# A change to a kernel

A Trainium2 kernel in raw Bass. Each change is traced through the code before it is run; then its result is given, and at the end why.

## The inputs

From the reference program:

~~~python
kernel_name = 'mk_cond_seq_d1_seqx_r8_391b67'
~~~

The reference program's inputs, by name, type and shape:

~~~text
x: float32 [128, 32, 128]
cond_1024: float32 [128, 128]
L0_cond_W_ada: float32 [128, 768]
L0_cond_b_ada: float32 [768]
L0_cond_Wq: float32 [128, 128]
L0_cond_bq: float32 [128]
L0_cond_Wk: float32 [128, 128]
L0_cond_bk: float32 [128]
L0_cond_Wv: float32 [128, 128]
L0_cond_bv: float32 [128]
L0_cond_Wo: float32 [128, 128]
L0_cond_bo: float32 [128]
L0_cond_W1: float32 [128, 512]
L0_cond_b1: float32 [512]
L0_cond_W2: float32 [512, 128]
L0_cond_b2: float32 [128]
~~~

## The kernel

This version passes the check below. Lines that stand in the diff are not repeated here, as marked.

~~~python
from contextlib import ExitStack
import concourse.bass as bass
from concourse import mybir
F32 = mybir.dt.float32
ALU = mybir.AluOpType
ACT = mybir.ActivationFunctionType
AX = mybir.AxisListType
class Step:
    def __init__(self, pair, parity):
        self.pair, self.parity = pair, parity
        self.t = pair * 2 + parity
    def plus(self, d):
        parity = (self.parity + d) % 2
        return Step(self.pair + (self.parity + d - parity) // 2, parity)
def dit_block(nc, x, cond, W_ada, b_ada, Wq, bq, Wk, bk, Wv, bv, Wo, bo, W1, b1, W2, b2, out):
    B, N, D = x.shape
    P = 128
    HD = 8
    H = D // HD
    Q4 = 4
    HQ = H // Q4
    FF = W1.shape[1]
    FC = FF // P
    GROUPS = B // Q4
    SB = 4
    T = SB * P
    NS = GROUPS // SB
    BS = SB * Q4
    VW = HD + 1
    EPS = 1e-05
    SCALE = float(1.0 / (HD ** 0.5))
    KINC = 16 * HQ
    FREE = 1
    assert N == 32 and D == P and B % (Q4 * SB) == 0 and NS % 2 == 0
    with ExitStack() as ctx:
        def sb(name, shape):
            return ctx.enter_context(nc.sbuf_tensor(name, shape, F32))
        def pb(name):
            return ctx.enter_context(nc.psum_tensor(name, [P, T], F32))
        def sem(name):
            return ctx.enter_context(nc.semaphore(name))
        x_sb = sb("x_sb", [P, NS * T])
        wada_sb = sb("wada_sb", [P, 6 * D])
        cond_sb = sb("cond_sb", [B, D])
        condT = sb("condT", [D, B])
        wq_sb, wk_sb, wv_in, wv_sb, wo_sb = (sb(n, [P, D]) for n in ("wq_sb", "wk_sb", "wv_in", "wv_sb", "wo_sb"))
        w1_sb = sb("w1_sb", [P, FF])
        w2_sb = sb("w2_sb", [P, FC * D])
        bias_rows = [sb(f"bias_rows{i}", [P, P]) for i in range(2)]
        NB0, NB1 = 9, 2 + FC
        biasT = sb("biasT", [P, NB0 + NB1])
        ADA_B, Q_B, K_B, V_B, O_B, F2_B, F1_B = 0, 6, 7, 8, NB0, NB0 + 1, NB0 + 2
        kmask = sb("kmask", [P, Q4])
        kbias = sb("kbias", [P, Q4])
        adaT = sb("adaT", [D, 6, B])
# ... lines 56 to 63 stand in the diff
        qT = [sb(f"qT{i}", [P, T]) for i in range(2)]
        kTm = sb("kTm", [P, Q4, T])
        vT = sb("vT", [P, T])
        vx = sb("vx", [P, T])
        kexp = [sb(f"kexp{i}", [P, H, T]) for i in range(2)]
        vexp = [sb(f"vexp{i}", [P, BS, Q4, HQ, VW]) for i in range(2)]
        smax = [sb(f"smax{i}", [P, H]) for i in range(2)]
        sdif = [sb(f"sdif{i}", [P, H * N]) for i in range(2)]
        prob = [sb(f"prob{i}", [P, H * N]) for i in range(2)]
        probT = [sb(f"probT{i}", [P, H * N]) for i in range(2)]
        rsum = [sb(f"rsum{i}", [P, H]) for i in range(2)]
        attn = [sb(f"attn{i}", [P, SB, D]) for i in range(2)]
        attnT = sb("attnT", [P, T])
        zT = sb("zT", [D, T])
        hid = sb("hid", [P, FC, T])
        ps_s = [pb("ps_s0"), pb("ps_s1")]
        ps_p = [pb("ps_p0"), pb("ps_p1")]
        ps_o = [pb("ps_o0"), pb("ps_o1")]
        ps_m = [pb("ps_m0"), pb("ps_m1")]
        ps_ff = [ps_s[0], ps_s[1], ps_o[1], ps_p[1]]
        x_in = [sem(f"x_in{t}") for t in range(NS)]
        (w_ada_in, w_qkv_in, w_late_in) = map(sem, ("w_ada_in", "w_qkv_in", "w_late_in"))
        rows_in = [sem(f"rows_in{i}") for i in range(2)]
        (rows_zero, id_zero, id_ready, consts_ready, vexp_zero, vexp_ones, wv_ready) = map(sem, (
            "rows_zero", "id_zero", "id_ready", "consts_ready", "vexp_zero", "vexp_ones", "wv_ready"))
        kexp_zero = [sem(f"kexp_zero{i}") for i in range(2)]
        (setupT_ready, setupT_copied, ada_ps, ada_ready, kmask_ready, kbias_ready, table_loaded) = map(sem, (
# ... lines 91 to 96 stand in the diff
        kexp_in = [sem(f"kexp_in{i}") for i in range(2)]
        (s_ps, max_ready, dif_ready, prob_ready, probT_ps, probT_ready, o_ps, rsum_ready, attn_ready) = map(sem, (
            "s_ps", "max_ready", "dif_ready", "prob_ready", "probT_ps", "probT_ready", "o_ps", "rsum_ready",
            "attn_ready"))
        (attnT_ps, attnT_ready, wo_ps, z_ready, zT_ps, x2_ready) = map(sem, (
            "attnT_ps", "attnT_ready", "wo_ps", "z_ready", "zT_ps", "x2_ready"))
        (ff_ps, hid_ready, w2_ps, z2_ready, z2T_ps, y_ready, y_out) = map(sem, (
            "ff_ps", "hid_ready", "w2_ps", "z2_ready", "z2T_ps", "y_ready", "y_out"))
        def tokens(t):
            return x_sb[:, bass.ds(t * T, T)]
        def ada(r, t):
# ... lines 108 to 115 stand in the diff
            body(Step(0, 0), True, False)
            with eng.Fori(0, (NS - 2) // 2) as i:
                body(Step(i, 1), False, False)
                body(Step(i + 1, 0), False, False)
            body(Step(NS // 2 - 1, 1), False, True)
        @block.sync
        def _(sp):
            def load_x(t):
                sp.dma_start(x_sb[:, t * T:(t + 1) * T].rearrange("p (g d) -> p g d", g=SB),
                             x[t * BS:(t + 1) * BS].rearrange("(g b) q d -> (b q) g d", g=SB)).then_inc(x_in[t], 16)
            def load_row(i, src, r, n):
                sp.dma_start(bias_rows[i][r:r + n, :], src.rearrange("(r p) -> r p", p=P)).then_inc(rows_in[i], 16)
            load_x(0)
            sp.wait_ge(rows_zero, 2)
            load_row(0, b_ada, ADA_B, 6)
            load_row(0, bk, K_B, 1)
            load_row(0, bq, Q_B, 1)
            sp.dma_start(bias_rows[0][V_B:V_B + 1, :].rearrange("o (h g d) -> o h g d", h=Q4, g=HQ),
                         bv.rearrange("(o g h d) -> o h g d", o=1, g=HQ, h=Q4)).then_inc(rows_in[0], 16)
            load_x(1)
            load_x(2)
            load_row(1, bo, 0, 1)
            load_row(1, b2, 1, 1)
            load_row(1, b1, 2, FC)
            for t in range(3, NS):
                load_x(t)
            def expand_k(s, early=False):
                sp.wait_ge(k_ready, s.t + 1)
                if not early:
                    sp.wait_ge(s_ps, s.t * SB - SB)
                for g in range(HQ):
                    rows = slice(g * Q4 * HD, (g + 1) * Q4 * HD)
                    sp.dma_start(kexp[s.parity][rows, g * Q4:(g + 1) * Q4, :],
                                 kTm[rows, :, :]).then_inc(kexp_in[s.parity], 16)
            for t in range(2):
                sp.wait_ge(kexp_zero[t], 2)
                expand_k(Step(0, t), True)
            with sp.Fori(1, NS // 2) as i:
                expand_k(Step(i, 0))
                expand_k(Step(i, 1))
            with sp.Fori(0, NS) as t:
                sp.wait_ge(y_ready, t + 1 + FREE)
                sp.dma_start(out[bass.ds(t * BS, BS)].rearrange("(g b) q d -> (b q) g d", g=SB),
                             tokens(t).rearrange("p (g d) -> p g d", g=SB)).then_inc(y_out, 16)
            sp.wait_ge(y_out, 16 * NS)
        @block.gpsimd
        def _(pool):
            for i in range(2):
                pool.memset(bias_rows[i][:, :], 0.0).then_inc(rows_zero, 1)
            pool.memset(ident[:, :], 0.0).then_inc(id_zero, 1)
            pool.memset(minus_half[:, :], -0.5).then_inc(consts_ready, 1)
# ... lines 167 to 187 stand in the diff
                pool.wait_ge(consts_ready, 1)
# ... lines 189 to 204 stand in the diff
            pool.wait_ge(vexp_zero, 2)
            for p in range(2):
# ... lines 207 to 218 stand in the diff
                    shift(Step(i, parity), 0)
# ... lines 220 to 241 stand in the diff
                pe.sem_inc(done, FREE)
            def xn_transposes(s, ln):
                pe.wait_ge(xn_ready, s.t + 1 + ln * NS)
                bank = ps_p[0] if ln else ps_m[0]
                for j in range(SB):
                    last = nc.tensor.transpose(bank[:, j * P:(j + 1) * P], xn[s.parity][:, j * P:(j + 1) * P],
                                               ident[:, :])
                last.then_inc(xnT_ps, 1)
            def project(s, w, bank, done):
                nc.tensor.matmul(bank[:, :], w[:, :], hT[s.parity][:, :], start=True, stop=True).then_inc(done, 1)
            def scores(s, j):
                for b in range(Q4):
                    q = slice(j * P + b * N, j * P + (b + 1) * N)
                    last = nc.tensor.matmul(ps_s[j % 2][b * N:(b + 1) * N, :], qT[s.parity][:, q],
                                            kexp[s.parity][:, :, q], start=True, stop=True)
                last.then_inc(s_ps, 1)
            def prob_transposes(j):
                for g in range(HQ):
                    c = slice(g * P, (g + 1) * P)
                    last = nc.tensor.transpose(ps_p[j % 2][:, c], prob[j % 2][:, c], ident[:, :])
                last.then_inc(probT_ps, 1)
            def values(s, j):
                for b in range(Q4):
                    for g in range(HQ):
                        o = g * Q4 * VW
                        last = nc.tensor.matmul(ps_o[j % 2][b * N:(b + 1) * N, o:o + Q4 * VW],
                                                probT[j % 2][:, g * P + b * N:g * P + (b + 1) * N],
                                                vexp[s.parity][:, j * Q4 + b, :, g, :], start=True, stop=True)
                last.then_inc(o_ps, 1)
            pe.wait_ge(id_ready, 1)
            pe.wait_ge(w_ada_in, 32)
            nc.tensor.transpose(ps_m[1][:, 0:P], cond_sb[:, :], ident[:, :]).then_inc(setupT_ready, 1)
            pe.wait_ge(rows_in[0], 16 * 4)
            nc.tensor.transpose(ps_p[0][:, 0:P], bias_rows[0][:, :], ident[:, :]).then_inc(setupT_ready, 1)
            pe.wait_ge(setupT_copied, 1)
            def condition(r, bank):
                nc.tensor.matmul(bank[:, :B], wada_sb[:, r * D:(r + 1) * D], condT[:, :],
                                 start=True, stop=True).then_inc(ada_ps, 1)
            condition(SCALE1, ps_o[0])
            condition(SHIFT1, ps_o[1])
            xn_transposes(Step(0, 0), 0)
            condition(GATE1, ps_s[0])
            condition(SHIFT2, ps_s[1])
            pe.wait_ge(ada_ready, 2)
            condition(SCALE2, ps_o[0])
            condition(GATE2, ps_o[1])
            pe.wait_ge(h_ready, 1)
            pe.wait_ge(w_qkv_in, 48)
            project(Step(0, 0), wk_sb, ps_m[1], k_ps)
            project(Step(0, 0), wq_sb, ps_m[0], q_ps)
            pe.wait_ge(wv_ready, 1)
            pe.wait_ge(q_ready, 1)
            project(Step(0, 0), wv_sb, ps_m[0], v_ps)
            pe.wait_ge(rows_in[1], 16 * 3)
# ... lines 296 to 303 stand in the diff
                    if j == 0:
                        pe.wait_ge(q_ready, s.t + 1)
                        pe.wait_ge(kexp_in[s.parity], (s.pair + 1) * KINC)
                    if not (first and j < 2):
# ... lines 308 to 324 stand in the diff
                        pe.wait_ge(prob_ready, n)
                        if not (first and j < 3):
                            pe.wait_ge(probT_ready, n - 2)
                        prob_transposes((j - 1) % SB)
                    if not (first and j < 2):
# ... lines 330 to 347 stand in the diff
                pe.wait_ge(attn_ready, s.t * SB + SB)
                pe.wait_ge(k_ready, k_read)
                for j in range(SB):
# ... lines 351 to 356 stand in the diff
                pe.wait_ge(v_ready, v_read)
                pe.wait_ge(z_ready, s.t + 1 + FREE)
                for j in range(SB):
                    last = nc.tensor.transpose(ps_m[0][:, j * P:(j + 1) * P], zT[:, j * P:(j + 1) * P], ident[:, :])
                last.then_inc(zT_ps, 1)
            both_phases_loop(pe, attend)
            def up(s, c, first):
                if c == 0:
                    pe.wait_ge(h_ready, s.t + 1 + NS)
                if not first:
                    pe.wait_ge(hid_ready, s.t * FC - FC + c + 1)
                nc.tensor.matmul(ps_ff[c][:, :], w1_sb[:, c * P:(c + 1) * P], hT[s.parity][:, :],
                                 start=True, stop=True).then_inc(ff_ps, 1)
            last_s = Step(NS // 2 - 1, 1)
            s0 = Step(0, 0)
            pe.wait_ge(prob_ready, GROUPS)
            pe.wait_ge(probT_ready, GROUPS - 2)
            prob_transposes(SB - 1)
            pe.wait_ge(probT_ready, GROUPS - 1)
            pe.wait_ge(attn_ready, GROUPS - 3)
            values(last_s, SB - 2)
            xn_transposes(s0, 1)
            pe.wait_ge(probT_ready, GROUPS)
            pe.wait_ge(attn_ready, GROUPS - 2)
            values(last_s, SB - 1)
            pe.wait_ge(dif_ready, GROUPS)
            up(s0, 0, True)
            up(s0, 1, True)
            attn_transposes(last_s, NS)
            up(s0, 2, True)
            out_project(last_s)
            up(s0, 3, True)
            pe.wait_ge(h_scaled, NS + 1)
            xn_transposes(s0.plus(1), 1)
            pe.wait_ge(x2_ready, NS - 1 + FREE)
            branch_transposes(last_s, NS)
            def branch2_transposes(s):
                pe.wait_ge(z2_ready, s.t + 1 + FREE)
                pe.wait_ge(x2_ready, NS + FREE)
                pe.wait_ge(y_ready, s.t + FREE)
                for j in range(SB):
                    last = nc.tensor.transpose(ps_m[0][:, j * P:(j + 1) * P], zT[:, j * P:(j + 1) * P], ident[:, :])
                last.then_inc(z2T_ps, 1)
            def feed(s, first, final):
                if not first:
# ... lines 402 to 414 stand in the diff
            both_phases_loop(pe, feed)
            branch2_transposes(last_s)
        @block.scalar
# ... lines 418 to 442 stand in the diff
                    act.wait_ge(s_ps, s.t * SB - SB)
                with_bias(qT[s.parity][:, :], ps_m[0], Q_B, q_ready)
            def take_v(s, early=False):
                act.wait_ge(v_ps, s.t + 1)
                if not early:
                    act.wait_ge(vx_ready, s.t)
# ... lines 449 to 455 stand in the diff
                                     vx[rows, :].rearrange("k (b g d) -> k b g d", b=BS, g=HQ),
                                     ACT.Copy).then_inc(vexp_ready, 1)
            def exps(n, j, early=False):
                act.wait_ge(dif_ready, n + 1)
                if early:
                    act.wait_ge(table_loaded, 1)
                if not early:
                    act.wait_ge(probT_ps, n - 1)
                nc.scalar.activation(prob[j % 2][:, :], sdif[j % 2][:, :], ACT.Exp, scale=SCALE).then_inc(prob_ready, 1)
            def take_probT(n, j, early=False):
                act.wait_ge(probT_ps, n + 1)
                if not early:
                    act.wait_ge(o_ps, n - 1)
                nc.scalar.activation(probT[j % 2][:, :], ps_p[j % 2][:, :], ACT.Copy).then_inc(probT_ready, 1)
            def gelu(s, c, first):
                act.wait_ge(ff_ps, s.t * FC + c + 1)
                if not first:
                    act.wait_ge(w2_ps, s.t + FREE)
                nc.scalar.activation(hid[:, c, :], ps_ff[c][:, :], ACT.Gelu,
                                     bias=biasT[:, F1_B + c:F1_B + c + 1]).then_inc(hid_ready, 1)
            def take_attnT(t):
                act.wait_ge(attnT_ps, t + 1 + FREE)
                act.wait_ge(wo_ps, t + FREE)
# ... lines 479 to 510 stand in the diff
                if c == 2:
                    take_attnT(NS - 1)
                gelu(s0, c, True)
            def gelus(s, first, final):
                if not first:
                    for c in range(FC):
                        gelu(s, c, False)
# ... lines 518 to 544 stand in the diff
                if ln and not early:
                    dve.wait_ge(ff_ps, s.t * FC - FC)
                elif not early:
                    dve.wait_ge(v_ps, s.t - 1)
                bank = ps_p[0] if ln else ps_m[0]
                nc.vector.tensor_tensor(per_batch(hT[s.parity][:, :]), per_batch(bank[:, :]),
                                        ada(SCALE2 if ln else SCALE1, s.t), ALU.mult).then_inc(h_scaled, 1)
            def v_blocks(s, early=False):
                dve.wait_ge(v_ready, s.t + 1)
                if not early:
                    dve.wait_ge(vexp_ready, s.t * Q4)
                nc.vector.transpose(vx[:, :], vT[:, :]).then_inc(vx_ready, 1)
            def less_max(n, j, early=False):
                heads = ps_s[j % 2][:, :].rearrange("p (h k) -> p h k", h=H)
                dve.wait_ge(s_ps, n + 1)
                if not early:
                    dve.wait_ge(dif_ready, n - 1)
                nc.vector.tensor_reduce(smax[j % 2][:, :], heads, axis=AX.X, op=ALU.max).then_inc(max_ready, 1)
                dve.wait_ge(max_ready, n + 1)
                if not early:
                    dve.wait_ge(prob_ready, n - 1)
                nc.vector.tensor_tensor(sdif[j % 2][:, :].rearrange("p (h k) -> p h k", h=H), heads,
                                        smax[j % 2][:, :].unsqueeze(2).to_broadcast([P, H, N]),
                                        ALU.subtract).then_inc(dif_ready, 1)
            def normalize_heads(s, j, n, early):
                heads = ps_o[j % 2][:, 0:H * VW].rearrange("p (h w) -> p h w", w=VW)
                dve.wait_ge(o_ps, n + 1)
                if not early:
                    dve.wait_ge(attn_ready, n - 1)
                nc.vector.reciprocal(rsum[j % 2][:, :].unsqueeze(2), heads[:, :, HD:VW]).then_inc(rsum_ready, 1)
                dve.wait_ge(rsum_ready, n + 1)
                if j == 0 and not early:
                    dve.wait_ge(attnT_ps, s.t - 1 + FREE)
                nc.vector.tensor_tensor(attn[s.parity][:, j, :].rearrange("p (h d) -> p h d", d=HD),
                                        heads[:, :, 0:HD], rsum[j % 2][:, :].unsqueeze(2).to_broadcast([P, H, HD]),
                                        ALU.mult).then_inc(attn_ready, 1)
            def gate(s, r, bias, bank, ps_done, zT_read, done):
                dve.wait_ge(ps_done, s.t + 1 + FREE)
                dve.wait_ge(zT_read, s.t + FREE)
                nc.vector.scalar_tensor_tensor(per_batch(zT[:, :]), per_batch(bank[:, :]), biasT[:, bias:bias + 1],
                                               ada(r, s.t), ALU.add, ALU.mult).then_inc(done, 1)
            def add_branch(s, ps_done, done):
                dve.wait_ge(ps_done, s.t + 1 + FREE)
                nc.vector.tensor_tensor(tokens(s.t), ps_m[0][:, :], tokens(s.t), ALU.add).then_inc(done, 1)
            for done in (x2_ready, z_ready, z2_ready, y_ready):
                dve.sem_inc(done, FREE)
            def stats_of(t):
                for j in range(SB):
                    group_stats(t, j)
# ... lines 594 to 600 stand in the diff
            dve.wait_ge(setupT_ready, 1)
            nc.vector.tensor_copy(condT[:, :], ps_m[1][:, 0:P]).then_inc(setupT_copied, 1)
            dve.wait_ge(setupT_ready, 2)
            nc.vector.tensor_copy(biasT[:, 0:NB0], ps_p[0][:, 0:NB0]).then_inc(setupT_copied, 1)
            dve.wait_ge(setupT_copied, 2)
            dve.wait_ge(kmask_ready, 1)
            nc.vector.tensor_scalar(kbias[:, :], kmask[:, :], biasT[:, K_B:K_B + 1], None, ALU.mult).then_inc(
                kbias_ready, 1)
            def take_condition(count, r, bank):
                dve.wait_ge(ada_ps, count)
                nc.vector.tensor_scalar(adaT[:, r, :], bank[:, :B], biasT[:, ADA_B + r:ADA_B + r + 1],
                                        1.0 if r in (SCALE1, SCALE2) else 0.0, ALU.add, ALU.add).then_inc(ada_ready, 1)
            take_condition(1, SCALE1, ps_o[0])
            take_condition(2, SHIFT1, ps_o[1])
            dve.wait_ge(ada_ready, 2)
            scale_h(Step(0, 0), 0, True)
            dve.memset(kexp[0][:, 0:H // 2, :], 0.0).then_inc(kexp_zero[0], 1)
            dve.wait_ge(x_in[1], 16)
# ... lines 619 to 625 stand in the diff
            take_condition(6, GATE2, ps_o[1])
# ... lines 627 to 634 stand in the diff
                    less_max(n, j, first and j < 2)
                    if j == 0 and not final:
# ... lines 637 to 650 stand in the diff
                            stats_of(t)
# ... lines 652 to 666 stand in the diff
            scale_h(Step(0, 0), 1, True)
            normalize_heads(last_s, SB - 1, GROUPS - 1, False)
# ... lines 669 to 681 stand in the diff
                        scale_h(s.plus(1), 1)
            both_phases_loop(dve, feed)
            gate(last_s, GATE2, F2_B, ps_o[0], w2_ps, z2T_ps, z2_ready)
            add_branch(last_s, z2T_ps, y_ready)
_INS = ['x', 'cond_1024', 'L0_cond_W_ada', 'L0_cond_b_ada', 'L0_cond_Wq', 'L0_cond_bq', 'L0_cond_Wk', 'L0_cond_bk',
        'L0_cond_Wv', 'L0_cond_bv', 'L0_cond_Wo', 'L0_cond_bo', 'L0_cond_W1', 'L0_cond_b1', 'L0_cond_W2',
        'L0_cond_b2']
def kernel(**inputs):
    import numpy as _np
    import concourse.bacc as _bacc
    from concourse import mybir as _mybir
    from concourse.bass_utils import run_bass_kernel_spmd as _run
    nc = _bacc.Bacc("TRN2", target_bir_lowering=False, num_devices=1)
    arrays, args = {}, []
    for name in _INS:
        a = _np.ascontiguousarray(inputs[name])
        arrays[f"in_{name}_dram"] = a
        args.append(nc.dram_tensor(f"in_{name}_dram", a.shape, _mybir.dt.from_np(a.dtype), kind="ExternalInput").ap())
    shape = inputs["x"].shape
    args.append(nc.dram_tensor("out_0_dram", shape, _mybir.dt.float32, kind="ExternalOutput").ap())
    dit_block(nc, *args)
    r = _run(nc, [arrays], core_ids=[0])
    return r.results[0]["out_0_dram"]
~~~

## The check

Each version is built for the chip and then run in the instruction-level simulator with its race detector on. The run must end, and the outputs must be finite and agree with the reference within bounds. A version can fail by a data race, a semaphore race, a deadlock, NaN or inf, wrong values, a read of memory that it has not written, or a refusal by the build. The simulator fills memory that was never written with NaN and refuses most reads of bytes that still belong to an earlier tile.

## Change 1, to the kernel above

~~~diff
--- before.py
+++ after.py
@@ -56,8 +56,9 @@
         ident = sb("ident", [P, P])
         minus_half = sb("minus_half", [P, GROUPS])
         bn = sb("bn", [P, GROUPS, 6])
-        mean = [sb(f"mean{i}", [P, GROUPS]) for i in (1, 2)]
-        rstd = [sb(f"rstd{i}", [P, GROUPS]) for i in (1, 2)]
+        mean1, rstd1 = sb("mean1", [P, GROUPS]), sb("rstd1", [P, GROUPS])
+        bn2 = sb("bn2", [P, SB, 6])
+        mean2, var2, rstd2 = ([sb(f"{n}_{i}", [P, SB]) for i in range(2)] for n in ("mean2", "var2", "rstd2"))
         ln_dif, ln_m2, ln_sq, ln_var = (sb(n, [P, GROUPS]) for n in ("ln_dif", "ln_m2", "ln_sq", "ln_var"))
         xn = [sb(f"xn{i}", [P, T]) for i in range(2)]
         hT = [sb(f"hT{i}", [D, T]) for i in range(2)]
@@ -91,6 +92,7 @@
             "setupT_ready", "setupT_copied", "ada_ps", "ada_ready", "kmask_ready", "kbias_ready", "table_loaded"))
         (bn_done, ln_step, ln_ready, rstd_ready, xn_sub, xn_ready) = map(sem, (
             "bn_done", "ln_step", "ln_ready", "rstd_ready", "xn_sub", "xn_ready"))
+        (bn2_done, ln2_step, var2_ready, rstd2_ready) = map(sem, ("bn2_done", "ln2_step", "var2_ready", "rstd2_ready"))
         (xnT_ps, h_scaled, h_ready) = map(sem, ("xnT_ps", "h_scaled", "h_ready"))
         (q_ps, k_ps, v_ps, q_ready, k_ready, v_ready, vx_ready, vexp_ready) = map(sem, (
             "q_ps", "k_ps", "v_ps", "q_ready", "k_ready", "v_ready", "vx_ready", "vexp_ready"))
@@ -108,8 +110,8 @@
             return adaT[:, r, bass.ds(t * BS, BS)].unsqueeze(2).to_broadcast([D, BS, N])
         def per_batch(ap):
             return ap.rearrange("p (b q) -> p b q", q=N)
-        def per_group(stat, t):
-            return stat[:, bass.ds(t * SB, SB)].unsqueeze(2).to_broadcast([P, SB, D])
+        def along_features(stat):
+            return stat.unsqueeze(2).to_broadcast([P, SB, D])
         SHIFT1, SCALE1, GATE1, SHIFT2, SCALE2, GATE2 = range(6)
         block = ctx.enter_context(nc.Block())
         def both_phases_loop(eng, body):
@@ -167,21 +169,30 @@
             pool.wait_ge(id_zero, 1)
             pool.affine_select(out=ident[:, :], in_=ident[:, :], compare_op=ALU.not_equal, fill=1.0, base=0,
                                pattern=[[-1, P]], channel_multiplier=1).then_inc(id_ready, 1)
-            def rstd_of(ln, c0, c1, count):
+            def rstd_of(c0, c1, count):
                 pool.wait_ge(ln_ready, count)
-                pool.tensor_tensor(rstd[ln][:, c0:c1], ln_var[:, c0:c1], minus_half[:, c0:c1],
+                pool.tensor_tensor(rstd1[:, c0:c1], ln_var[:, c0:c1], minus_half[:, c0:c1],
                                    ALU.pow).then_inc(rstd_ready, 1)
+                pool.wait_ge(rstd_ready, count)
             def normalize(s, ln, unused=False):
                 n = ln * NS
+                if ln:
+                    pool.wait_ge(var2_ready, s.t + 1)
+                    pool.tensor_tensor(rstd2[s.parity][:, :], var2[s.parity][:, :], minus_half[:, 0:SB],
+                                       ALU.pow).then_inc(rstd2_ready, 1)
+                    pool.wait_ge(rstd2_ready, s.t + 1)
+                    mean, rstd = mean2[s.parity][:, :], rstd2[s.parity][:, :]
+                else:
+                    mean, rstd = mean1[:, bass.ds(s.t * SB, SB)], rstd1[:, bass.ds(s.t * SB, SB)]
                 if not unused:
                     pool.wait_ge(xnT_ps, s.t - 1 + n)
                 pool.wait_ge(consts_ready, 1)
                 x3 = tokens(s.t).rearrange("p (g d) -> p g d", g=SB)
                 xn3 = xn[s.parity][:, :].rearrange("p (g d) -> p g d", g=SB)
-                nc.gpsimd.tensor_tensor(xn3, x3, per_group(mean[ln], s.t), ALU.subtract).then_inc(xn_sub, 1)
+                nc.gpsimd.tensor_tensor(xn3, x3, along_features(mean), ALU.subtract).then_inc(xn_sub, 1)
                 pool.wait_ge(xn_sub, s.t + 1 + n)
                 pool.wait_ge(consts_ready, 1)
-                nc.gpsimd.tensor_tensor(xn3, xn3, per_group(rstd[ln], s.t), ALU.mult).then_inc(xn_ready, 1)
+                nc.gpsimd.tensor_tensor(xn3, xn3, along_features(rstd), ALU.mult).then_inc(xn_ready, 1)
             def shift(s, ln):
                 n = ln * NS
                 pool.wait_ge(h_scaled, s.t + 1 + n)
@@ -189,16 +200,14 @@
                 h = per_batch(hT[s.parity][:, :])
                 nc.gpsimd.tensor_tensor(h, h, ada(SHIFT2 if ln else SHIFT1, s.t), ALU.add).then_inc(h_ready, 1)
             pool.wait_ge(consts_ready, 1)
-            rstd_of(0, 0, SB, 1)
-            pool.wait_ge(rstd_ready, 1)
+            rstd_of(0, SB, 1)
             normalize(Step(0, 0), 0, True)
             pool.wait_ge(w_qkv_in, 48)
             pool.tensor_copy(wv_sb[:, :].rearrange("p (h g d) -> p h g d", h=Q4, g=HQ),
                              wv_in[:, :].rearrange("p (g h d) -> p h g d", h=Q4, g=HQ)).then_inc(wv_ready, 1)
             shift(Step(0, 0), 0)
             pool.memset(kexp[0][:, H // 2:H, :], 0.0).then_inc(kexp_zero[0], 1)
-            rstd_of(0, SB, 2 * SB, 2)
-            pool.wait_ge(rstd_ready, 2)
+            rstd_of(SB, 2 * SB, 2)
             normalize(Step(0, 1), 0, True)
             for p in range(2):
                 pool.memset(vexp[p][:, :, :, :, :], 0.0).then_inc(vexp_zero, 1)
@@ -207,12 +216,11 @@
                 for h4 in range(Q4):
                     pool.memset(vexp[p][32 * h4:32 * h4 + 32, :, h4, :, HD:VW], 1.0).then_inc(vexp_ones, 1)
             pool.wait_ge(vexp_ones, 2 * Q4)
+            pool.memset(kexp[1][:, H // 2:H, :], 0.0).then_inc(kexp_zero[1], 1)
             shift(Step(0, 1), 0)
-            rstd_of(0, 2 * SB, 3 * SB, 3)
-            pool.wait_ge(rstd_ready, 3)
+            rstd_of(2 * SB, 3 * SB, 3)
             normalize(Step(1, 0), 0)
-            rstd_of(0, 3 * SB, GROUPS, 4)
-            pool.wait_ge(rstd_ready, 4)
+            rstd_of(3 * SB, GROUPS, 4)
             normalize(Step(1, 1), 0)
             with pool.Fori(1, NS // 2 - 1) as i:
                 for parity in range(2):
@@ -220,22 +228,14 @@
                     normalize(Step(i + 1, parity), 0)
             shift(Step(NS // 2 - 1, 0), 0)
             shift(Step(NS // 2 - 1, 1), 0)
-            rstd_of(1, 0, (NS - 2) * SB, 5)
-            pool.wait_ge(rstd_ready, 5)
             normalize(Step(0, 0), 1)
             normalize(Step(0, 1), 1)
             shift(Step(0, 0), 1)
-            normalize(Step(1, 0), 1)
             shift(Step(0, 1), 1)
-            rstd_of(1, (NS - 2) * SB, GROUPS, 6)
-            pool.wait_ge(rstd_ready, 6)
-            normalize(Step(1, 1), 1)
-            with pool.Fori(1, NS // 2 - 1) as i:
+            with pool.Fori(1, NS // 2) as i:
                 for parity in range(2):
+                    normalize(Step(i, parity), 1)
                     shift(Step(i, parity), 1)
-                    normalize(Step(i + 1, parity), 1)
-            shift(Step(NS // 2 - 1, 0), 1)
-            shift(Step(NS // 2 - 1, 1), 1)
         @block.tensor
         def _(pe):
             for done in (attnT_ps, wo_ps, zT_ps, w2_ps, z2T_ps):
@@ -296,8 +296,6 @@
             nc.tensor.transpose(ps_p[1][:, 0:P], bias_rows[1][:, :], ident[:, :]).then_inc(setupT_ready, 1)
             pe.wait_ge(ada_ready, 6)
             pe.wait_ge(setupT_copied, 3)
-            pe.wait_ge(vexp_ones, 2 * Q4)
-            pe.wait_ge(w_late_in, 48)
             def attend(s, first, final):
                 for j in range(SB):
                     n = s.t * SB + j
@@ -308,17 +306,19 @@
                         pe.wait_ge(dif_ready, n - 1)
                     scores(s, j)
                     if j == 0 and not final:
-                        if first:
-                            pe.wait_ge(v_ready, 1)
-                        else:
+                        pe.wait_ge(v_ready, s.t + 1)
+                        if not first:
                             pe.wait_ge(x2_ready, s.t - 1 + FREE)
                         xn_transposes(s.plus(1), 0)
                     if j == 1 and not final:
-                        pe.wait_ge(h_scaled, s.t + 2)
-                        project(s.plus(1), wq_sb, ps_m[0], q_ps)
-                    if j == 2 and not final:
-                        pe.wait_ge(q_ready, s.t + 2)
-                        project(s.plus(1), wv_sb, ps_m[0], v_ps)
+                        pe.wait_ge(h_ready, s.t + 2)
+                        if first:
+                            pe.wait_ge(k_ready, 1)
+                        else:
+                            pe.wait_ge(z_ready, s.t - 1 + FREE)
+                        project(s.plus(1), wk_sb, ps_m[1], k_ps)
+                    if j == 2 and not first:
+                        attn_transposes(s.plus(-1), NS if final else s.t + 2)
                     if j == 3 and not first:
                         out_project(s.plus(-1))
                     if not (first and j == 0):
@@ -330,18 +330,16 @@
                         before = s if j > 1 else s.plus(-1)
                         pe.wait_ge(probT_ready, n - 1)
                         pe.wait_ge(vexp_ready, before.t * Q4 + Q4)
+                        if first and j == 2:
+                            pe.wait_ge(vexp_ones, 2 * Q4)
                         if not (first and j < 4):
                             pe.wait_ge(attn_ready, n - 3)
                         values(before, (j - 2) % SB)
-                    if j == 0 and not final:
-                        pe.wait_ge(h_ready, s.t + 2)
-                        if first:
-                            pe.wait_ge(k_ready, 1)
-                        else:
-                            pe.wait_ge(z_ready, s.t - 1 + FREE)
-                        project(s.plus(1), wk_sb, ps_m[1], k_ps)
-                    if j == 2 and not first:
-                        attn_transposes(s.plus(-1), NS if final else s.t + 2)
+                    if j == 1 and not final:
+                        project(s.plus(1), wq_sb, ps_m[0], q_ps)
+                    if j == 2 and not final:
+                        pe.wait_ge(q_ready, s.t + 2)
+                        project(s.plus(1), wv_sb, ps_m[0], v_ps)
                     if j == 3 and not first:
                         branch_transposes(s.plus(-1), NS if final else s.t + 2)
             def attn_transposes(s, k_read):
@@ -351,6 +349,7 @@
                     last = nc.tensor.transpose(ps_m[1][:, j * P:(j + 1) * P], attn[s.parity][:, j, :], ident[:, :])
                 last.then_inc(attnT_ps, 1)
             def out_project(s):
+                pe.wait_ge(w_late_in, 48)
                 pe.wait_ge(attnT_ready, s.t + 1)
                 nc.tensor.matmul(ps_m[1][:, :], wo_sb[:, :], attnT[:, :], start=True, stop=True).then_inc(wo_ps, 1)
             def branch_transposes(s, v_read):
@@ -402,13 +401,13 @@
                     for c in range(FC):
                         up(s, c, False)
                     branch2_transposes(s.plus(-1))
-                    if not final:
-                        pe.wait_ge(h_scaled, s.t + 1 + NS)
-                        xn_transposes(s.plus(1), 1)
                 for c in range(FC):
                     pe.wait_ge(hid_ready, s.t * FC + c + 1)
                     if c == 0 and not first:
                         pe.wait_ge(z2_ready, s.t + FREE)
+                    if c == 2 and not first and not final:
+                        pe.wait_ge(h_scaled, s.t + 1 + NS)
+                        xn_transposes(s.plus(1), 1)
                     last = nc.tensor.matmul(ps_o[0][:, :], w2_sb[:, c * D:(c + 1) * D], hid[:, c, :],
                                             start=(c == 0), stop=(c == FC - 1))
                 last.then_inc(w2_ps, 1)
@@ -418,25 +417,25 @@
         def _(act):
             act.dma_start(wada_sb[:, :], W_ada).then_inc(w_ada_in, 16)
             act.dma_start(cond_sb[:, :], cond).then_inc(w_ada_in, 16)
+            act.wait_ge(consts_ready, 1)
+            nc.scalar.activation(prob[0][:, 0:1], minus_half[:, 0:1], ACT.Exp).then_inc(table_loaded, 1)
             for dst, src in ((wk_sb, Wk), (wq_sb, Wq), (wv_in, Wv)):
                 act.dma_start(dst[:, :], src).then_inc(w_qkv_in, 16)
             act.dma_start(wo_sb[:, :], Wo).then_inc(w_late_in, 16)
             act.dma_start(w1_sb[:, :], W1).then_inc(w_late_in, 16)
             act.dma_start(w2_sb[:, :].rearrange("p (c d) -> p c d", c=FC),
                           W2.rearrange("(c p) d -> p c d", p=P)).then_inc(w_late_in, 16)
-            act.wait_ge(consts_ready, 1)
-            nc.scalar.activation(prob[0][:, 0:1], minus_half[:, 0:1], ACT.Exp).then_inc(table_loaded, 1)
             def with_bias(dst, bank, r, done):
                 nc.scalar.activation(dst, bank[:, :], ACT.Identity, bias=biasT[:, r:r + 1]).then_inc(done, 1)
-            def take_k(s, early=False):
+            def take_k(s, h4, early=False):
                 act.wait_ge(k_ps, s.t + 1)
-                if not early:
+                if h4 == 0 and not early:
                     before = s.plus(-1)
                     act.wait_ge(kexp_in[before.parity], (before.pair + 1) * KINC)
-                for h4 in range(Q4):
-                    last = nc.scalar.activation(kTm[:, h4, :], ps_m[1][:, :], ACT.Identity,
-                                                scale=kmask[:, h4:h4 + 1], bias=kbias[:, h4:h4 + 1])
-                last.then_inc(k_ready, 1)
+                last = nc.scalar.activation(kTm[:, h4, :], ps_m[1][:, :], ACT.Identity,
+                                            scale=kmask[:, h4:h4 + 1], bias=kbias[:, h4:h4 + 1])
+                if h4 == Q4 - 1:
+                    last.then_inc(k_ready, 1)
             def take_q(s, early=False):
                 act.wait_ge(q_ps, s.t + 1)
                 if not early:
@@ -449,7 +448,9 @@
                 with_bias(vT[:, :], ps_m[0], V_B, v_ready)
             def place_v(s, h4, early=False):
                 act.wait_ge(vx_ready, s.t + 1)
-                if not early:
+                if early:
+                    act.wait_ge(vexp_zero, 2)
+                else:
                     act.wait_ge(o_ps, s.t * SB - SB)
                 rows = slice(h4 * N, (h4 + 1) * N)
                 nc.scalar.activation(vexp[s.parity][rows, :, h4, :, 0:HD],
@@ -479,32 +480,34 @@
                 nc.scalar.activation(attnT[:, :], ps_m[1][:, :], ACT.Copy).then_inc(attnT_ready, 1)
             act.wait_ge(kbias_ready, 1)
             s0 = Step(0, 0)
-            take_k(s0, True)
+            for h4 in range(Q4):
+                take_k(s0, h4, True)
             take_q(s0, True)
             take_v(s0, True)
-            act.wait_ge(vexp_zero, 2)
-            for h4 in range(Q4):
-                place_v(s0, h4, True)
             def attend(s, first, final):
                 for j in range(SB):
                     n = s.t * SB + j
-                    if j == 1 and not final:
+                    if j == 2 and not final:
                         take_q(s.plus(1), first)
-                    if j == 2 and not final:
+                    if j == 3 and not final:
                         take_v(s.plus(1))
                     if not (first and j == 0):
                         take_probT(n - 1, (j - 1) % SB, first and j < 3)
-                    if j == 3 and not final:
-                        place_v(s.plus(1), 0, first)
-                        place_v(s.plus(1), 1, first)
+                    if j == 0:
+                        place_v(s, 0, first)
+                        place_v(s, 1, first)
+                    if j == 1 and not final:
+                        take_k(s.plus(1), 0)
+                        take_k(s.plus(1), 1)
                     exps(n, j, first and j < 2)
-                    if j == 0 and not final:
-                        take_k(s.plus(1))
+                    if j == 0:
+                        place_v(s, 2, first)
+                        place_v(s, 3, first)
+                    if j == 1 and not final:
+                        take_k(s.plus(1), 2)
+                        take_k(s.plus(1), 3)
                     if j == 2 and not first:
                         take_attnT(s.t - 1)
-                    if j == 3 and not final:
-                        place_v(s.plus(1), 2, first)
-                        place_v(s.plus(1), 3, first)
             both_phases_loop(act, attend)
             take_probT(GROUPS - 1, SB - 1)
             for c in range(FC):
@@ -518,27 +521,36 @@
             both_phases_loop(act, gelus)
         @block.vector
         def _(dve):
-            steps = [0]
-            def ln_link(instruction):
-                steps[0] += 1
-                instruction.then_inc(ln_step, 1)
-                dve.wait_ge(ln_step, steps[0])
             def group_stats(t, j):
                 nc.vector.bn_stats(bn[:, bass.ds(t * SB + j, 1), :],
                                    x_sb[:, bass.ds(t * T + j * D, D)]).then_inc(bn_done, 1)
-            def combine(ln, c0, c1):
+            def combine(bn_of, mean, dif, m2, sq, var, count, done):
+                me, m2e, mo, m2o = (bn_of[:, :, i] for i in (1, 2, 4, 5))
+                step = ln2_step if done is var2_ready else ln_step
+                nc.vector.tensor_tensor(mean, me, mo, ALU.add).then_inc(step, 1)
+                nc.vector.tensor_tensor(dif, me, mo, ALU.subtract).then_inc(step, 1)
+                nc.vector.tensor_tensor(m2, m2e, m2o, ALU.add).then_inc(step, 1)
+                dve.wait_ge(step, count + 3)
+                nc.vector.tensor_scalar(mean, mean, 0.5, None, ALU.mult).then_inc(step, 1)
+                nc.vector.scalar_tensor_tensor(sq, dif, 0.25, dif, ALU.mult, ALU.mult).then_inc(step, 1)
+                nc.vector.tensor_scalar(m2, m2, 1.0 / D, EPS, ALU.mult, ALU.add).then_inc(step, 1)
+                dve.wait_ge(step, count + 6)
+                nc.vector.tensor_tensor(var, m2, sq, ALU.add).then_inc(done, 1)
+            def combine1(c0, c1, k):
                 c = slice(c0, c1)
-                me, m2e, mo, m2o = (bn[:, c, i] for i in (1, 2, 4, 5))
-                nc.vector.tensor_tensor(mean[ln][:, c], me, mo, ALU.add).then_inc(ln_step, 1)
-                nc.vector.tensor_tensor(ln_dif[:, c], me, mo, ALU.subtract).then_inc(ln_step, 1)
-                steps[0] += 2
-                ln_link(nc.vector.tensor_tensor(ln_m2[:, c], m2e, m2o, ALU.add))
-                nc.vector.tensor_scalar(mean[ln][:, c], mean[ln][:, c], 0.5, None, ALU.mult).then_inc(ln_step, 1)
-                nc.vector.scalar_tensor_tensor(ln_sq[:, c], ln_dif[:, c], 0.25, ln_dif[:, c], ALU.mult,
-                                               ALU.mult).then_inc(ln_step, 1)
-                steps[0] += 2
-                ln_link(nc.vector.tensor_scalar(ln_m2[:, c], ln_m2[:, c], 1.0 / D, EPS, ALU.mult, ALU.add))
-                nc.vector.tensor_tensor(ln_var[:, c], ln_m2[:, c], ln_sq[:, c], ALU.add).then_inc(ln_ready, 1)
+                combine(bn[:, c, :], mean1[:, c], ln_dif[:, c], ln_m2[:, c], ln_sq[:, c], ln_var[:, c], 6 * k, ln_ready)
+            def stats2(s, early=False):
+                if not early:
+                    dve.wait_ge(var2_ready, s.t)
+                for g in range(SB):
+                    last = nc.vector.bn_stats(bn2[:, g, :], x_sb[:, bass.ds(s.t * T + g * D, D)])
+                last.then_inc(bn2_done, 1)
+                dve.wait_ge(bn2_done, s.t + 1)
+                if not early:
+                    dve.wait_ge(xn_ready, NS + s.t - 1)
+                c = slice(0, SB)
+                combine(bn2, mean2[s.parity][:, :], ln_dif[:, c], ln_m2[:, c], ln_sq[:, c], var2[s.parity][:, :],
+                        s.t * 6, var2_ready)
             def scale_h(s, ln, early=False):
                 n = ln * NS
                 dve.wait_ge(xnT_ps, s.t + 1 + n)
@@ -594,7 +606,7 @@
             dve.wait_ge(x_in[0], 16)
             stats_of(0)
             dve.wait_ge(bn_done, SB)
-            combine(0, 0, SB)
+            combine1(0, SB, 0)
             dve.wait_ge(id_ready, 1)
             nc.vector.tensor_reduce(kmask[:, :], ident[:, :].rearrange("p (g h d) -> p h g d", g=HQ, h=Q4),
                                     axis=AX.XY, op=ALU.add).then_inc(kmask_ready, 1)
@@ -619,7 +631,7 @@
             stats_of(1)
             dve.wait_ge(bn_done, 2 * SB)
             dve.wait_ge(rstd_ready, 1)
-            combine(0, SB, 2 * SB)
+            combine1(SB, 2 * SB, 1)
             take_condition(3, GATE1, ps_s[0])
             take_condition(4, SHIFT2, ps_s[1])
             take_condition(5, SCALE2, ps_o[0])
@@ -627,8 +639,7 @@
             dve.wait_ge(setupT_ready, 3)
             nc.vector.tensor_copy(biasT[:, NB0:NB0 + NB1], ps_p[1][:, 0:NB1]).then_inc(setupT_copied, 1)
             v_blocks(Step(0, 0), True)
-            for p in range(2):
-                dve.memset(kexp[1][:, p * H // 2:(p + 1) * H // 2, :], 0.0).then_inc(kexp_zero[1], 1)
+            dve.memset(kexp[1][:, 0:H // 2, :], 0.0).then_inc(kexp_zero[1], 1)
             def attend(s, first, final):
                 for j in range(SB):
                     n = s.t * SB + j
@@ -637,14 +648,12 @@
                         scale_h(s.plus(1), 0, first)
                     if j == 3 and not first:
                         gate(s.plus(-1), GATE1, O_B, ps_m[1], wo_ps, zT_ps, z_ready)
+                    if j == 3 and not final:
+                        v_blocks(s.plus(1))
                     if not (first and j < 2):
                         normalize_heads(s if j > 1 else s.plus(-1), (j - 2) % SB, n - 2, first)
-                    if j == 2 and not final:
-                        v_blocks(s.plus(1))
                     if j == 3 and not first:
                         add_branch(s.plus(-1), zT_ps, x2_ready)
-                        dve.wait_ge(x2_ready, s.t + FREE)
-                        stats_of(s.plus(-1).t)
                     if first:
                         for t in ((2,), (3, 4), (5, 6), (7,))[j]:
                             dve.wait_ge(x_in[t], 16)
@@ -652,15 +661,13 @@
                         if j == 0:
                             dve.wait_ge(bn_done, 3 * SB)
                             dve.wait_ge(rstd_ready, 2)
-                            combine(0, 2 * SB, 3 * SB)
+                            combine1(2 * SB, 3 * SB, 2)
                         if j == 3:
                             dve.wait_ge(bn_done, GROUPS)
                             dve.wait_ge(rstd_ready, 3)
-                            combine(0, 3 * SB, GROUPS)
-                    if final and j == 0:
-                        dve.wait_ge(bn_done, GROUPS + (NS - 2) * SB)
-                        dve.wait_ge(rstd_ready, 4)
-                        combine(1, 0, (NS - 2) * SB)
+                            combine1(3 * SB, GROUPS, 3)
+                    if final and j < 2:
+                        stats2(Step(0, j), True)
             both_phases_loop(dve, attend)
             last_s = Step(NS // 2 - 1, 1)
             normalize_heads(last_s, SB - 2, GROUPS - 2, False)
@@ -669,13 +676,10 @@
             gate(last_s, GATE1, O_B, ps_m[1], wo_ps, zT_ps, z_ready)
             scale_h(Step(0, 1), 1, True)
             add_branch(last_s, zT_ps, x2_ready)
-            dve.wait_ge(x2_ready, NS + FREE)
-            stats_of(last_s.t)
-            dve.wait_ge(bn_done, 2 * GROUPS)
-            dve.wait_ge(rstd_ready, 5)
-            combine(1, (NS - 2) * SB, GROUPS)
             def feed(s, first, final):
                 if not first:
+                    if not final:
+                        stats2(s.plus(1))
                     gate(s.plus(-1), GATE2, F2_B, ps_o[0], w2_ps, z2T_ps, z2_ready)
                     add_branch(s.plus(-1), z2T_ps, y_ready)
                     if not final:
~~~

### Trace

1. The hunks in order.
 - Statistics buffers: `mean1`, `rstd1`; new `bn2`, and `mean2`, `var2`, `rstd2` in pairs by parity.
 - Semaphores: `bn2_done`, `ln2_step`, `var2_ready`, `rstd2_ready`.
 - `per_group` becomes `along_features`.
 - Pool: `rstd_of` waits for itself; `normalize` computes `rstd2` for LN2; a `kexp[1]` half is cleared here; the LN2 loop runs normalize then shift.
 - PE setup: the `vexp_ones` and `w_late_in` waits move.
 - PE `attend`: K projection goes to j=1, Q to the end of j=1, V to the end of j=2, `attn_transposes` ahead of `values`.
 - PE `feed`: `xn_transposes` goes inside the W2 group at c=2.
 - ACT: table load earlier; `take_k` split by h4; `take_q`, `take_v`, `place_v` move.
 - DVE: `combine` generalized, `stats2` added, `v_blocks` at j=3, LN2 statistics per step.

2. Sizes. The x loads name t up to 7 and `stats_of` covers (2,),(3,4),(5,6),(7,), so NS=8, GROUPS=32, SB=4; HQ=Q4=4, H=16; four `ps_ff` banks give FC=4. Two [P,32] pairs (512 B per partition) become 256 B, plus 96 B for `bn2` and 96 B for the three pairs. Four semaphores more leave the visible list below the 256 on the core, of which some are reserved. The names `mean2_0` and so on are distinct.

3. New operands. `bn_of[:, :, i]` gives [P,4] on `bn2` and on `bn[:, c, :]`. All tiles start at partition 0, so no DVE or Pool operand pair crosses quadrants. Pool's `pow` reads `var2` and `minus_half[:, 0:SB]`, both SBUF. In `normalize` the `minus_half` read follows Pool's earlier waits on `consts_ready`.

4. `combine`: is any value read before it lands? The Trainium skill on VectorE says a same-engine read after write needs a wait. Three writes, then `wait_ge(step, count + 3)`; three more, then `count + 6`; then var. LN1 counts 6k for k=0..3: 3,6 / 9,12 / 15,18 / 21,24. LN2 counts 6·s.t on its own `ln2_step`. Every link is held. `mean` is complete before the var add issues, so `var2_ready` covers it.

5. Does the early `stats2(Step(0,1), True)` overwrite scratch? It skips `var2_ready`. `bn2` was read by the first three instructions of step 0's combine, confirmed by ln2_step ≥ 3. `ln_dif` was released at ≥ 6. `ln_m2` and `ln_sq` are read by step 0's var add, which has no direct wait. Before they are rewritten DVE waits `bn2_done` ≥ 2, posted by a later instruction of the same FIFO queue, the skill's strict FIFO for this engine. That var add has thus completed.

6. Parity reuse. `stats2` at step t waits `xn_ready` ≥ 8+t-1. Step t-2's LN2 normalize posts 8+t-1, so `mean2` and `var2` of that parity are free: t=2 needs 9, t=7 needs 14. `rstd2` is rewritten only after `var2_ready` ≥ t+1, which itself follows that wait, so the older multiply is finished.

7. Is the residual in `x_sb` final when `stats2` reads it? Step 0's `add_branch` runs in attend(1), step 1's in attend(2); both are read in attend(7), after many DVE waits on later DVE increments. Step 7's is before `feed`, and is read in feed(6). Pool's read of tokens follows `var2_ready`, hence the add as well. The later y add to tokens(t) comes after z2T of step t, downstream of its normalize.

8. Feed cycle, trip s=1. DVE: stats2(2) needs var2_ready 2 and xn_ready 9, both early. Pool: after shift(1), normalize(2) needs var2_ready 3 and xnT_ps 9. PE: ups(1), branch2(0) on DVE's gate(0), W2 c=0,1, then h_scaled 10 and xn_transposes(2). DVE: scale_h(2), letting Pool do shift(2), letting PE do up(2). A middle trip s=4 repeats with 5. At s=6 stats2(7) and the transposes of 7 occur; s=7 is final and has neither. Pool's `Fori(1, NS // 2)` covers steps 2..7. No cycle.

9. Does a transpose inside the open W2 group break accumulation? W2 accumulates in `ps_o[0]`, the transpose writes `ps_p[0]`, a different bank; `first_mm` clears only its own bank. `ps_p[0]` was last read by scale_h(s), closed by `pe.wait_ge(h_scaled, s.t + 1 + NS)`.

10. `ps_m[0]` in attend(t). xn transposes: `v_ready` ≥ t+1 frees V, x2_ready t-1+FREE frees branch(t-2). Q: `h_ready` ≥ t+2, waited at the start of j=1, implies scale_h has read the bank. V: `q_ready` ≥ t+2. Branch: v_ready t+2. Final trip: branch(6) requires z_ready from gate(6), later on DVE than add_branch(5).

11. `ps_m[1]`. K(t+1): first trip k_ready 1, else z_ready t-1+FREE, which is gate(t-2). Attn transposes: k_ready t+2, posted by the fourth `take_k`. Final: attn_ready 28 comes from a DVE instruction after gate(5), so the bank is free.

12. Attend cycle, middle t=3. PE j=1 K needs h_ready 5: DVE j=0 scale_h(4), then Pool shift(4), whose predecessor normalize(5) needs xnT_ps 4, done. ACT j=1 takes K, posting k_ready 5. PE j=1 does values of (2,3), DVE j=1 normalizes giving attn_ready 12, so PE j=2 attn transposes proceed. ACT j=2 takes Q; PE ends j=2 with V. ACT j=3 takes V; DVE j=3 gate then v_blocks(4), needing vexp_ready 16, posted at ACT j=0. First trip: Pool reaches shift(1) with no dependence on ln_ready 3. ln_ready 4 comes at DVE j=3 of attend(0), before attend(1) needs shift(2).

13. `place_v(s)` at j=0. vx_ready t+1 was posted in attend(t-1) j=3, or before the loop for 0. o_ps ≥ 4t-4 frees the vexp parity. Step 1 has no `vexp_zero` wait of its own; ACT already waited it in step 0. Values of step 0 wait vexp_ready 4 and `vexp_ones` 8. vT is rewritten after vx_ready t+1; vx after vexp_ready 4(t+1).

14. Removed and moved waits. `w_late_in` 48 now heads `out_project`, in attend(1) before any W1 or W2 matmul. `kexp_zero[1]` receives one from DVE and one from Pool on disjoint halves; SP still waits 2. kTm: `take_k` h4=0 waits the prior kexp_in, and h4=1..3 follow it in the FIFO. hT: V is still the last reader, so the v_ps wait in `scale_h` holds. The table activation waits `consts_ready`.

15. No fault was found. The riskiest access is the early step-1 `stats2` reusing `ln_m2` and `ln_sq`, closed by `dve.wait_ge(bn2_done, s.t + 1)`. The forecast is that this version passes.

Verdict before the run: it passes the check (chance of passing: 86 in 100).

### Result

The version passed the check.

## Why change 1 passed

A near version failed with a data race:

~~~text
PsumBankConflict: PSUM bank conflict (core 0): PE WRITE(ps_m0) and the earlier Activation READ(ps_m0) both use PSUM bank 6, partitions 0-31, and nothing orders them: the earlier instruction is Activation instruction #30 and engine PE is only synchronized with Activation instructions through #29.
Prior Instruction I-1308 : ACT Activation wait:S[vx_ready]>=1 out=[dt.float32@vT_set:[[512, 128], [1, 512]]] in=[dt.float32@ps_m0_set:[[512, 128], [1, 512]], dt.float32@biasT_set+8:[[15, 128], [1, 1]], 1, 0] func=ActivationFunctionType.Identity  update:S[v_ready]++1
[cut]
~~~

From that version to this one:

~~~diff
--- before.py
+++ after.py
@@ -307,7 +307,6 @@
                     scores(s, j)
                     if j == 0 and not final:
-                        if first:
-                            pe.wait_ge(v_ready, 1)
-                        else:
+                        pe.wait_ge(v_ready, s.t + 1)
+                        if not first:
                             pe.wait_ge(x2_ready, s.t - 1 + FREE)
                         xn_transposes(s.plus(1), 0)
~~~

The weakest spot is the rewrite of `ps_m[0]` by `xn_transposes(s.plus(1), 0)` at j=0 of step t=1. The line that holds it is `pe.wait_ge(v_ready, s.t + 1)`.

The change moves `take_v(s.plus(1))` on ACT from j=2 to j=3. In the earlier kernel it preceded `exps(2)`, and PE's `pe.wait_ge(prob_ready, n)` at n=3 covered it before step 1. Now it precedes `exps(3)`, whose `prob_ready` 4 PE awaits only after these transposes.

The near version has only `pe.wait_ge(x2_ready, s.t - 1 + FREE)` there. At t=1 that asks for 1, which DVE's opening `dve.sem_inc(done, FREE)` already gives. From t=2 the wait needs an `add_branch` that follows `v_blocks` in DVE's queue, and `v_blocks` waits on `v_ready`, so the bank is covered.

The message fits: the prior reader waits `S[vx_ready]>=1`, which is `take_v` of step 1, reads `ps_m0` and posts `v_ready`. PE was synchronized through #29, and the reader is #30. The PE instruction has no printed id; the transpose of step 2 is likely.

The rule is in the message: two engines on one bank and partitions must be ordered. The Trainium skill's PSUM page agrees. Chip behaviour: not run.

The trace in hindsight. Step 10 decided it: "v_ready ≥ t+1 frees V" is the very wait the near version lacks after the first trip. It did not note that at t=1 `x2_ready` is met by FREE alone, nor that moving `take_v` removed the cover from `prob_ready`.

Step 11 is false at t=1: "else z_ready t-1+FREE, which is gate(t-2)". There the wait asks for 1, which `sem_inc` gives, and no gate stands behind it. K(2) is covered instead by the `kexp_in` wait before `scores`, since `expand_k` first waits `k_ready` 2.

Step 3 is false for one call: `combine1(3 * SB, GROUPS, 3)` takes columns 12 to 31, so `bn_of[:, :, i]` is [P,20] there, not [P,4]. All operands of that call share the slice, so the verdict does not change.

Step 15 ranked the `ln_m2` and `ln_sq` reuse as riskiest; the near run points to `ps_m[0]`. The pass shows no fault in the simulator's schedule of the waits.

To carry over. When a PSUM reader moves later in its engine's queue, recheck which wait covers the bank's next writer. Test the first trips by number, since a semaphore incremented in advance can make a wait empty there.
